# A change to a kernel

A Trainium2 kernel in raw Bass. Each change is traced through the code before it is run; then its result is given, and at the end why.

## The inputs

From the reference program:

~~~python
kernel_name = 'mk_decoder_preln_d1_seqx_r4_1d4873'
~~~

The reference program's inputs, by name, type and shape:

~~~text
x: float32 [8, 256, 256]
ctx_1024: float32 [8, 256, 256]
L0_attn_W_K: float32 [256, 256]
L0_attn_W_V: float32 [256, 256]
L0_attn_W1: float32 [64, 256]
L0_attn_W2: float32 [256, 64]
L0_attn_m1: float32 [64, 256]
L0_attn_m2: float32 [256, 64]
L0_xattn_Wq: float32 [256, 256]
L0_xattn_bq: float32 [256]
L0_xattn_Wk: float32 [256, 256]
L0_xattn_bk: float32 [256]
L0_xattn_Wv: float32 [256, 256]
L0_xattn_bv: float32 [256]
L0_ffn_Wqkv: float32 [6, 256, 3072]
L0_ffn_q_scale: float32 [6, 64]
L0_ffn_k_scale: float32 [6, 64]
L0_ffn_Wo: float32 [6, 1024, 256]
L0_ffn_ln_g: float32 [6, 256]
L0_ffn_ln_b: float32 [6, 256]
L0_ffn_W1: float32 [6, 256, 1364]
L0_ffn_b1: float32 [6, 1364]
L0_ffn_W2: float32 [6, 682, 256]
L0_ffn_b2: float32 [6, 256]
~~~

## The kernel

This version passes the check below. Parts that the changes do not touch are left out, as marked.

~~~python
import concourse.bass as bass
from concourse import mybir
from contextlib import ExitStack
FP32 = mybir.dt.float32
FP32R = mybir.dt.float32r
ALU = mybir.AluOpType
ACT = mybir.ActivationFunctionType
AXIS_X = mybir.AxisListType.X
P = 128
BATCH, TOKENS, DIM = 8, 256, 256
TILES = TOKENS // P
HALVES = DIM // P
MEMORY = 64
DEPTH, HEADS, HEAD_DIM, WINDOW = 6, 16, 64, 64
INNER = HEADS * HEAD_DIM
FFN = int(DIM * 4 * 2 / 3)
FFN_TILES = (FFN + P - 1) // P
FFN_REST = FFN - (FFN_TILES - 1) * P
# ... lines 19 to 23 left out
PAIRS = HEADS // 2
GROUPS = 2
GROUP_HEADS = HEADS // GROUPS
GROUP = GROUP_HEADS * HEAD_DIM
W1_COLS = 2 * FFN + FFN_TILES * P - FFN
BAND = TILES * P
# ... lines 30 to 32 left out
WIDE_FILLS = 7
WEIGHT_PIECES = (6, 6, 4, 3, 3, 3)
# ... lines 35 to 40 stand in the diff
    2: [("unit", 1, 3), ("rotate", 1, 2), ("turn", 1, 0)],
    3: [("rotate", 1, 3), ("project_out", 0), ("turn", 1, 1)],
# ... lines 43 to 49 left out
    11: [("value", 0), ("rotate", 0, 3), ("turn", 0, 1), ("unit", 0, 4), ("low", 0)],
    12: [("value", 1), ("down", 0), ("turn", 0, 2), ("low", 1)],
    13: [("value", 2), ("down", 1), ("turn", 0, 3), ("low", 2)],
# ... lines 53 to 64 stand in the diff
for _tick in range(HEADS):
    for _item in SCHEDULE[_tick]:
# ... lines 67 to 69 left out
def wait(eng, semaphore, value):
    if not isinstance(value, int) or value > 0:
        eng.wait_ge(semaphore, value)
def wait_apart(eng, semaphore, value, passed):
    eng.wait_ge(semaphore, value)
# ... lines 75 to 85 stand in the diff
        if isinstance(self.n, int) and HEADS * self.n + t - lag < 0:
            return None
        if not self.attend and t >= lag:
            return None
        return HEADS * self.n + t - lag
    def dense(self, t):
        for item in SCHEDULE[t]:
            kind = item[0]
            if kind in ("unit", "rotate", "turn"):
                if (self.late if item[1] else self.early):
                    yield item
            elif kind == "input":
                if self.early:
# ... lines 99 to 114 stand in the diff
                  switch="ffn", next_batch=1, ffn_batch=BATCH - 1))
    last = DEPTH - 1
    with eng.Fori(1, BATCH - 1) as b:
        slot(Slot(last * BATCH + b, last, next_batch=b + 1, ffn_batch=b - 1))
# ... lines 119 to 125 stand in the diff
        self.D = D
        self.qkv = two("w_qkv", [P, HALVES, 3, GROUPS, GROUP])
        self.out = two("w_out", [P, PAIRS, DIM])
        self.up = two("w_up", [P, HALVES, W1_COLS])
# ... lines 130 to 143 stand in the diff
        if blk < 2:
            return [[(s[:, k, c], self.qkv[0][:, k, c, blk, :], self.qkv[1][:, k, c, blk, :])] for k in range(HALVES) for c in range(3)]
        if blk == 2:
            return [[(s[:, k:k + 2], self.out[0][:, k:k + 2], self.out[1][:, k:k + 2])] for k in range(0, PAIRS, 2)]
        if blk < 5:
            pieces = []
            for a in range(0, FFN, 2 * P):
                b = min(a + 2 * P, FFN)
                at = FFN if blk == 3 else 0
                pieces.append([(s[:, :, a:b], self.up[0][:, :, at + a:at + b], self.up[1][:, :, at + a:at + b])])
            return pieces
# ... lines 155 to 188 stand in the diff
            return ctx.enter_context(nc.sbuf_tensor(name, shape, dt))
        def sem(name):
            return ctx.enter_context(nc.semaphore(name))
# ... lines 192 to 246 left out
        def _(sp):
            for k in range(QUAD):
                sp.dma_start(x[k][:], as_tiles(D["x"][k])).then_inc(x_in[0], 16)
            sp.dma_start(T["ident"][:], D["ident"]).then_inc(weights_in, 16)
            sp.dma_start(T["mask"][:], D["mask"]).then_inc(weights_in, 16)
            for dst, src in ((wk_mem, "mem_wk"), (w1t_mem, "mem_w1t"), (wq, "cross_wq"), (wk, "cross_wk"), (wv, "cross_wv")):
                sp.dma_start(dst[:], D[src].rearrange("(k p) n -> p k n", p=P)).then_inc(weights_in, 16)
            sp.dma_start(w2t_mem[:], D["mem_w2t"]).then_inc(weights_in, 16)
            sp.dma_start(bqk[:], D["cross_bqk"]).then_inc(weights_in, 16)
            sp.dma_start(bv[:], D["cross_bv"].broadcast_to([P, DIM])).then_inc(weights_in, 16)
            def load_context(k):
                sp.dma_start(ctxT[k % QUAD][:], D["ctxT"][k].rearrange("(k p) t -> p k t", p=P)).then_inc(ctx_in, 16)
            for k in range(QUAD):
                load_context(k)
# ... lines 261 to 273 stand in the diff
                    sp.dma_start(as_tiles(D["x2"][k]), x[k][:]).then_inc(x2_stored, 16)
                for j in range(QUAD):
                    k = i * QUAD + j
                    sp.wait_ge(normed, ln_index(i, 2, j) + 1)
                    sp.dma_start(as_tiles(D["y"][k]), y[j][:]).then_inc(y_stored, 16)
            sp.wait_ge(x2_stored, BATCH * 16)
            sp.wait_ge(y_stored, BATCH * 16)
# ... lines 281 to 355 left out
        def _(act):
            for i in range(QUADS):
                for j in range(QUAD):
# ... lines 359 to 365 stand in the diff
                for j in range(QUAD):
                    act.wait_ge(kv_ready, i * (2 * QUAD) + j + 1)
# ... lines 368 to 370 left out
                    last.then_inc(k_out, 1)
                for j in range(QUAD):
# ... lines 373 to 379 stand in the diff
                        act.wait_ge(y_stored, i * (16 * QUAD))
                    for m in range(HALVES):
                        last = act.activation(qT[j][:, m, :], bank[j][0][:, m, :], ACT.Identity, bias=bqk[:, m:m + 1])
                    last.then_inc(q_out, 1)
                for j in range(QUAD):
                    act.wait_ge(shift, i * QUAD + j + 1)
                    for t in range(TILES):
                        last = act.activation(pr[j][:, t, :], bank[j][1][:, t, :], ACT.Exp, bias=nb[j][:, t:t + 1],
# ... lines 388 to 394 stand in the diff
        @block.gpsimd
        def _(pool):
# ... lines 397 to 400 left out
            for i, s in LN_ORDER:
                for j in range(QUAD):
                    k = ln_index(i, s, j)
                    wait_apart(pool, moments, k + 1, passed)
                    pool.tensor_scalar(mv[j][:, :, 1], mv[j][:, :, 1], EPS, None, ALU.add).then_inc(pool_step, 1)
                    pool.wait_ge(pool_step, k + 2)
# ... lines 407 to 413 stand in the diff
            dve.tensor_copy(hidden_w[:], bank[0][1][:, :, 0:MEMORY]).then_inc(folded, 1)
# ... lines 415 to 434 left out
            for i in range(QUADS):
# ... lines 436 to 445 left out
                for j in range(QUAD):
# ... lines 447 to 450 left out
                    dve.tensor_scalar(nb[j][:], mx[j][:], -(DIM ** -0.5), None, ALU.mult).then_inc(shift, 1)
# ... lines 452 to 465 left out
def layers(nc, T, D, W):
    with ExitStack() as ctx:
        def sb(name, shape, dt=FP32):
            return ctx.enter_context(nc.sbuf_tensor(name, shape, dt))
        def sem(name):
            return ctx.enter_context(nc.semaphore(name))
        w_qkv, w_out, w_up, w_down = W.qkv, W.out, W.up, W.down
# ... lines 473 to 501 left out
        project = [ctx.enter_context(nc.psum_tensor(f"project{i}", [P, GROUP], FP32)) for i in range(2)]
        score = [ctx.enter_context(nc.psum_tensor(f"score{i}", [P, GROUP], FP32)) for i in range(2)]
        turned = ctx.enter_context(nc.psum_tensor("turned", [P, GROUP], FP32))
# ... lines 505 to 511 stand in the diff
        filled, act_read, dve_read = sem("filled"), sem("act_read"), sem("dve_read")
# ... lines 513 to 518 left out
        attn_projected, acc_read, shifted = sem("attn_projected"), sem("acc_read"), sem("shifted")
        ln_stated, ln_moments, ln_root, ln_done = sem("ln_stated"), sem("ln_moments"), sem("ln_root"), sem("ln_done")
        ln_floor = sem("ln_floor")
        wide_filled, wide_read = sem("wide_filled"), sem("wide_read")
        xn_high, xn_low = sem("xn_high"), sem("xn_low")
        h_high, h_low, h_used, res_ready = sem("h_high"), sem("h_low"), sem("h_used"), sem("res_ready")
# ... lines 525 to 532 left out
        def turn_fill(m, g, u):
# ... lines 534 to 544 stand in the diff
                wait(sp, parts_ready, layer * (BATCH * ROTATIONS))
                sp.dma_start(tables[:], D["rope"]).then_inc(tables_loaded, 16)
            def load_scales(layer):
                wait(sp, tables_built, layer)
                sp.dma_start(qk_scales[:], D["qk_scales"][layer].rearrange("(a b c) -> a b c", a=2, b=2).unsqueeze(0)
                             .broadcast_to([P, 2, 2, HEAD_DIM // 2])).then_inc(scales_loaded, 16)
            def load_mid(m, g):
                sp.wait_ge(act_read, unit_fill(m, g, 5))
                cols = slice(g * GROUP, (g + 1) * GROUP)
                sp.dma_start(v_mid[0:WINDOW, cols], v[WINDOW:P, 0, cols]).then_inc(mid_loaded, 16)
                sp.dma_start(v_mid[WINDOW:P, cols], v[0:WINDOW, 1, cols]).then_inc(mid_loaded, 16)
            def load_params(layer):
# ... lines 557 to 562 stand in the diff
                if s.early:
                    wait(sp, filled, n * FILLS + 2)
                    sp.dma_start(y_in[:], as_tiles(D["y"][s.next_batch])).then_inc(y_loaded, 16)
                if isinstance(n, int) and n == -1:
                    load_tables(0)
                    load_scales(0)
                    load_params(0)
# ... lines 570 to 575 stand in the diff
                    wait(sp, acc_read, f * 2 + 1 + 1)
                    if s.last:
                        sp.wait_ge(res_ready, f)
                    else:
                        wait(sp, xn_low, f + 1)
                    sp.dma_start(xn[1:SHIFT_WIDE + 1, :, P:DIM], res[0:SHIFT_WIDE, :, P:DIM]).then_inc(shifted, 16)
                    sp.dma_start(xn[SHIFT_WIDE + 1:P, :, P:DIM], res[SHIFT_WIDE:P - 1, :, P:DIM]).then_inc(shifted, 16)
                    sp.dma_start(xn[0:1, 1, P:DIM], res[P - 1:P, 0, P:DIM]).then_inc(shifted, 16)
# ... lines 584 to 610 stand in the diff
            PASSES = ((0, 0), (1, 0), (0, 1))
            def bank_free(x, m):
# ... lines 613 to 618 left out
                wait(pe, act_read, step * FILLS + y)
                if y <= DVE_READS:
                    wait(pe, dve_read, step * DVE_READS + y)
            def dense(s, item):
                n, kind = s.n, item[0]
# ... lines 624 to 632 left out
                elif kind == "unit":
                    g, u = item[1:]
# ... lines 635 to 641 stand in the diff
                    x = 2 + 10 * g + UNIT_AT[g][u]
# ... lines 643 to 648 left out
                elif kind == "turn":
# ... lines 650 to 655 left out
                    for p in range(4):
                        cols = slice(p * P, (p + 1) * P)
                        if u % 2:
                            last = pe.transpose(bank[:, cols], with_cos[:, u, cols], ident[:])
                        else:
                            pe.matmul(bank[:, cols], with_cos[:, u, cols], ident[:], start=True, stop=False, is_transpose=True)
                            last = pe.matmul(bank[:, cols], with_sin[:, u, cols], ident[:], start=False, stop=True, is_transpose=True)
                    last.then_inc(filled, 1)
# ... lines 664 to 670 stand in the diff
                        for a, w in PASSES:
                            last = pe.matmul(acc[:, t, :], oT[a][:, p, t * P:(t + 1) * P], w_out[w][:, p, :],
                                             start=(p == 0 and (a, w) == PASSES[0]), stop=(p == PAIRS - 1 and (a, w) == PASSES[-1]))
                    if t == TILES - 1:
                        last.then_inc(attn_projected, 1)
                elif kind == "norm_turn":
                    pe.wait_ge(ln_done, f + 1)
                    wait(pe, wide_read, f * WIDE_FILLS + 1)
# ... lines 679 to 681 left out
                    last.then_inc(wide_filled, 1)
                elif kind in ("gate", "value"):
# ... lines 684 to 691 stand in the diff
                        for h in range(HALVES):
                            for a, w in PASSES:
                                last = pe.matmul(wide[:, k, :], w_up[w][:, h, col:col + P], xnT[a][:, h, :],
                                                 start=(h == 0 and (a, w) == PASSES[0]), stop=(h == HALVES - 1 and (a, w) == PASSES[-1]))
                    last.then_inc(wide_filled, 1)
# ... lines 697 to 703 stand in the diff
                        j = 2 * i + k
                        rows = P if j < FFN_TILES - 1 else FFN_REST
# ... lines 706 to 710 left out
                    last.then_inc(h_used, 1)
            def pair_scores(s, t, H):
# ... lines 713 to 715 left out
                wait(pe, scores_masked, H)
                sides = [slice(HEAD_DIM * side, HEAD_DIM * side + HEAD_DIM) for side in range(2)]
                pe.sem_inc(passed, 1)
# ... lines 719 to 725 left out
            def turn_pair(t, H):
                pe.wait_ge(probs_scaled, H + 1)
                wait(pe, probsT_copied, H - 1)
# ... lines 729 to 733 left out
            def pair_mix(n, t, H, Q):
# ... lines 735 to 738 left out
                wait(pe, out_split, Q)
# ... lines 740 to 743 left out
                for o, cols, pT in sides:
                    pe.matmul(o[:, P:P + WINDOW], v_mid[:, cols], pT[:, P:P + WINDOW], start=True, stop=True)
                for o, cols, pT in sides:
# ... lines 747 to 752 stand in the diff
                        pair_scores(s, t, s.head(t, 0))
                    if t % 2 == 0 and s.head(t, 4) is not None:
                        pair_mix(s.n, (t - 4) % HEADS, s.head(t, 4), s.n * PAIRS + (t - 4) // 2)
                    if t % 2 == 1 and s.head(t, 2) is not None:
                        turn_pair((t - 2) % HEADS, s.head(t, 2))
                    for item in s.dense(t):
                        dense(s, item)
            pe.sem_inc(h_used, 1)
            run_slots(pe, slot)
        @block.scalar
        def _(act):
            def dense(s, item):
                n, kind = s.n, item[0]
                f = n - 1
                if kind == "input":
                    m = n + 1
                    for h in range(HALVES):
                        act.wait_ge(filled, m * FILLS + h + 1)
                        act.copy(xT[0][:, h, h:h + TOKENS], project[h][:, 0:TOKENS]).then_inc(act_read, 1)
                elif kind == "unit":
# ... lines 773 to 776 left out
                    if u < 4:
# ... lines 778 to 782 left out
                        act.copy(with_cos[:, u, :], bank[:]).then_inc(act_read, 1)
                    else:
                        wait(act, mixed, m * HEADS - HEADS + GROUP_HEADS * (g + 1) if not (isinstance(m, int) and m == 0) else 0)
                        act.copy(v[:, u - 4, g * GROUP:(g + 1) * GROUP], bank[:]).then_inc(act_read, 1)
                elif kind == "turn":
# ... lines 788 to 792 left out
                    dst = (kT if u % 2 else qT)[:, 4 * g:4 * g + 4, (u // 2) * P:(u // 2 + 1) * P]
                    act.copy(dst, bank[:].rearrange("p (a b) -> p a b", a=4)).then_inc(act_read, 1)
                elif kind == "norm_turn":
                    act.wait_ge(wide_filled, f * WIDE_FILLS + 1)
                    act.wait_ge(params_loaded, s.layer * 32 + 32)
                    at = 2 * FFN_TILES
# ... lines 799 to 804 left out
                elif kind == "gate":
                    i = item[1]
                    act.wait_ge(wide_filled, f * WIDE_FILLS + 2 + i)
                    if i == 0:
                        wait(act, h_low, f * 3 + 1)
# ... lines 810 to 814 left out
                elif kind == "value":
                    i = item[1]
                    act.wait_ge(wide_read, f * WIDE_FILLS + 5 + i + 1)
                    wait(act, h_used, f * 3 + i + 1)
                    if i < 2:
                        act.copy(hT[0][:], gates[:, 2 * i:2 * i + 2, :]).then_inc(h_high, 1)
                    else:
                        act.copy(hT[0][:, 0, :], gates[:, 4, :])
                        act.copy(hT[0][0:FFN_REST, 1, :], gates[0:FFN_REST, 5, :]).then_inc(h_high, 1)
            def slot(s):
                if isinstance(s.n, int) and s.n == -1:
                    act.wait_ge(cleared, 2)
                for t in range(HEADS):
                    H = s.head(t, 2)
                    if H is not None and t % 2 == 1:
                        act.wait_ge(probs_turned, H + 1)
                        wait(act, mixed, H - 1)
                        act.copy(probsT[:].rearrange("p a b -> p (a b)"), turned[:]).then_inc(probsT_copied, 2)
                    H = s.head(t, 4)
                    if H is not None and t % 2 == 0:
                        pair = ((t - 4) % HEADS) // 2
                        act.wait_ge(mixed, H + 2)
                        if pair == 0:
                            wait(act, attn_projected, s.n)
                        act.copy(oT[0][:, pair, :], mix[:, pair % 2, :]).then_inc(out_high, 1)
                    H = s.head(t, 0)
                    if H is not None:
                        act.wait_ge(scores_masked, H + 1)
                        for i in range(TILES):
                            cols = slice(i * P, (i + 1) * P)
                            last = act.activation(probs[:, t % 4, cols], probs[:, t % 4, cols], ACT.Exp,
                                                  bias=shift[:, t % 2, i:i + 1], scale=-1.0, accum_out=sums[:, t % 4, i:i + 1])
# ... lines 847 to 855 stand in the diff
            pool.memset(xn[0:1, 0, P:DIM], 0.0).then_inc(row_cleared, 1)
            for part in range(2):
                pool.memset(xT[part][:].bitcast(FP32), 0.0).then_inc(cleared, 1)
            def dense(s, item):
                n, kind = s.n, item[0]
                f = n - 1
                if kind == "rotate":
# ... lines 863 to 865 left out
                    if u % 2 == 0:
                        wait(pool, scores_masked, m * HEADS - HEADS + GROUP_HEADS * (g + 1) if not (isinstance(m, int) and m == 0) else 0)
# ... lines 868 to 884 left out
                elif kind == "norm_turn":
                    wait_apart(pool, xn_low, f + 1 + 1, passed)
                    if not s.last:
                        pool.memset(xn[0:1, 0, P:DIM], 0.0).then_inc(row_cleared, 1)
                    pool.wait_ge(params_loaded, s.layer * 32 + 32)
                    add = pool.tensor_tensor(res[:], res[:], b_down[:].unsqueeze(1).broadcast_to([P, TILES, DIM]), ALU.add)
                    if s.last:
                        add.then_inc(bias_added, 1)
                        pool.wait_ge(bias_added, s.ffn_batch + 1)
                        pool.wait_ge(x2_loaded, s.ffn_batch * 16 + 16)
                        add = pool.tensor_tensor(res[:], res[:], xn[:], ALU.add)
                        add.then_inc(x2_added, 1)
                        pool.wait_ge(x2_added, s.ffn_batch + 1)
                        pool.sem_inc(res_ready, 1)
                        pool.memset(xn[0:1, 0, P:DIM], 0.0).then_inc(row_cleared, 1)
                    else:
                        add.then_inc(res_ready, 1)
            def slot(s):
# ... lines 903 to 908 stand in the diff
            def build_tables(layer):
                dve.wait_ge(scales_loaded, layer * 16 + 16)
                dve.wait_ge(tables_loaded, layer * 16 + 16)
                for part in range(2):
                    scale = qk_scales[:, part].unsqueeze(1).broadcast_to([P, TILES, 2, HEAD_DIM // 2])
                    for k, sc in ((0, scale), (1, scale[:, :, ::-1, :])):
                        last = dve.tensor_tensor(tables[:, 2 * part + k].rearrange("p t (a b) -> p t a b", a=2),
                                                 tables[:, 2 * part + k].rearrange("p t (a b) -> p t a b", a=2), sc, ALU.mult)
                last.then_inc(tables_built, 1)
                dve.wait_ge(tables_built, layer + 1)
            def dense(s, item):
                n, kind = s.n, item[0]
                f = n - 1
                if kind == "input":
                    m = n + 1
                    for h in range(HALVES):
                        dve.wait_ge(act_read, m * FILLS + h + 1)
                        dve.tensor_tensor(xT[1][:, h, h:h + TOKENS], project[h][:, 0:TOKENS], xT[0][:, h, h:h + TOKENS].bitcast(FP32),
                                          ALU.subtract).then_inc(dve_read, 1)
                elif kind == "rotate":
# ... lines 929 to 935 left out
                    def table(k):
# ... lines 937 to 945 left out
                    dve.tensor_tensor(heads(with_cos[:, u, :]), heads(with_cos[:, u, :]), table(2 * c), ALU.mult).then_inc(parts_ready, 1)
# ... lines 947 to 984 left out
                elif kind == "low":
# ... lines 986 to 989 left out
                    else:
                        dve.tensor_tensor(hT[1][:, 0, :], gates[:, 4, :], hT[0][:, 0, :].bitcast(FP32), ALU.subtract)
                        dve.tensor_tensor(hT[1][0:FFN_REST, 1, :], gates[0:FFN_REST, 5, :], hT[0][0:FFN_REST, 1, :].bitcast(FP32),
                                          ALU.subtract).then_inc(h_low, 1)
                elif kind == "residual":
                    dve.wait_ge(h_used, f * 3 + 3 + 1)
                    dve.wait_ge(res_ready, f + 1)
                    dve.tensor_tensor(res[:], acc[:], res[:], ALU.add).then_inc(acc_read, 1)
            def slot(s):
                if isinstance(s.n, int) and s.n == -1:
                    build_tables(0)
                for t in range(HEADS):
                    h4 = (t - 1) % 4
                    before = s.head(t, 1)
                    if before is not None:
                        dve.wait_ge(exp_done, before + 1)
                        dve.reciprocal(inv_sums[:, h4, :], sums[:, h4, :]).then_inc(sums_inverted, 1)
                    H = s.head(t, 0)
                    if H is not None:
                        if t % GROUP_HEADS == 0:
                            dve.wait_ge(rotated, s.n * ROTATIONS + 4 * (t // GROUP_HEADS) + 4)
                        dve.wait_ge(scores_ready, H + 1)
                        wait(dve, probs_turned, H - 3)
                        dve.sem_inc(passed, 1)
                        for i, (a, b) in enumerate(((0, P), (P, BAND))):
                            last = dve.tensor_tensor_reduce(out=probs[:, t % 4, a:b], in0=score[t % 2][:, a:b], in1=mask[:, a:b],
                                                            scale=query_scale[:, i, t:t + 1], scalar=3e38, op0=ALU.add, op1=ALU.min,
                                                            accum_out=shift[:, t % 2, i:i + 1])
                        last.then_inc(scores_masked, 1)
                    if before is not None:
                        dve.wait_ge(sums_inverted, before + 1)
                        for i, (a, b) in enumerate(((0, P), (P, BAND))):
                            last = dve.tensor_scalar(probs[:, h4, a:b], probs[:, h4, a:b], inv_sums[:, h4, i:i + 1], None, ALU.mult)
                        last.then_inc(probs_scaled, 1)
                    if t % 2 == 0 and s.head(t, 4) is not None:
                        pair = ((t - 4) % HEADS) // 2
                        dve.wait_ge(out_high, s.n * PAIRS + (t - 4) // 2 + 1)
                        dve.tensor_tensor(oT[1][:, pair, :], mix[:, pair % 2, :], oT[0][:, pair, :].bitcast(FP32),
# ... lines 1028 to 1037 stand in the diff
def decoder_kernel(nc, D):
    with ExitStack() as ctx:
        T = {
            "ident": ctx.enter_context(nc.sbuf_tensor("ident", [P, P], FP32)),
            "mask": ctx.enter_context(nc.sbuf_tensor("mask", [P, BAND], FP32)),
            "half": ctx.enter_context(nc.sbuf_tensor("half", [P, GROUP_HEADS], FP32)),
        }
        W = Weights(nc, ctx, D)
# ... lines 1046 to 1068 left out
def kernel(**inputs):
# ... lines 1070 to 1072 left out
    a = {k: np.asarray(v) for k, v in inputs.items()}
    def columns(rows):
        tiles = (rows.shape[1] + P - 1) // P
# ... lines 1076 to 1081 stand in the diff
        "ctxT": a["ctx_1024"].transpose(0, 2, 1),
        "mem_wk": a["L0_attn_W_K"],
        "mem_w1t": a["L0_attn_W1"].T,
        "mem_w2t": a["L0_attn_W2"].T,
        "cross_wq": a["L0_xattn_Wq"],
        "cross_wk": a["L0_xattn_Wk"],
# ... lines 1088 to 1097 stand in the diff
        "qk_scales": np.concatenate([a["L0_ffn_q_scale"], a["L0_ffn_k_scale"]], axis=1),
    }
    arrays.update(shape_constants())
    arrays = {k: np.ascontiguousarray(v) for k, v in arrays.items()}
    nc = bacc.Bacc("TRN2", target_bir_lowering=False, num_devices=1)
# ... lines 1103 to 1108 stand in the diff
    r = run_bass_kernel_spmd(nc, [{f"in_{name}": v for name, v in arrays.items()}], core_ids=[0])
    return r.results[0]["out"]
~~~

## The check

Each version is built for the chip and then run in the instruction-level simulator with its race detector on. The run must end, and the outputs must be finite and agree with the reference within bounds. A version can fail by a data race, a semaphore race, a deadlock, NaN or inf, wrong values, a read of memory that it has not written, or a refusal by the build. The simulator fills memory that was never written with NaN and refuses most reads of bytes that still belong to an earlier tile. The race detector takes semaphore waits and drains, with what follows from them, as order. Queue order serves between TensorE's matmuls and transposes, except in the row-tile case below; on another engine it does not order a compute instruction's write after an earlier compute instruction's read, whatever the distance. It also counts as data races, when nothing orders them, two engines on one PSUM bank and 32-partition quadrant, reads included; two matmuls from different row tiles of one tiling mode into one bank and quadrant; and two Pool instructions in which different Q7 cores both read or both write the same 16 partitions, the cores being counted from each operand's start partition. A wait on an engine's compute instruction covers its earlier compute instructions. Most reads of SBUF or PSUM bytes last written under another tensor's name are refused, padding included.

## Change 1, to the kernel above

~~~diff
--- before.py
+++ after.py
@@ -35,6 +35,12 @@
 LAYER_PIECES = sum(WEIGHT_PIECES)
 PIECES_UPTO = [sum(WEIGHT_PIECES[:blk]) for blk in range(len(WEIGHT_PIECES) + 1)]
 WEIGHT_LOADS = (32, 64, 80, 112, 112, 144)
+LAYER_COLS = (HALVES * 3 * GROUP, HALVES * 3 * GROUP, PAIRS * DIM, HALVES * FFN, HALVES * FFN, FFN_TILES * DIM)
+COLS_UPTO = [sum(LAYER_COLS[:blk]) for blk in range(len(LAYER_COLS) + 1)]
+SLOT_CHUNKS, CHUNK_PIECES = 2, 2
+LAYER_CHUNKS = SLOT_CHUNKS * (BATCH - 2)
+CHUNK = COLS_UPTO[-1] // LAYER_CHUNKS
+PIECE = CHUNK // CHUNK_PIECES
 SCHEDULE = {
     0: [("unit", 1, 0)],
     1: [("rotate", 1, 0), ("unit", 1, 1), ("rotate", 1, 1), ("unit", 1, 2)],
@@ -53,12 +59,8 @@
     14: [("down", 2)],
     15: [("unit", 0, 5), ("residual",)],
 }
-SPLITS = {
-    "projections": {0: [(0, 0), (0, 1)], 3: [(0, 2), (0, 3)], 4: [(0, 4), (0, 5)],
-                    8: [(1, 0)], 9: [(1, 1)], 11: [(1, 2)], 12: [(1, 3)], 13: [(1, 4)], 14: [(1, 5)]},
-    "ffn": {7: [(2, 0), (2, 1)], 8: [(2, 2), (2, 3)], 11: [(3, 0), (3, 1)], 12: [(3, 2)], 13: [(4, 0), (4, 1)],
-            14: [(4, 2), (5, 0)], 15: [(5, 1), (5, 2)]},
-}
+SPLIT_HIGH = {3: [(0, 0), (0, 1)], 12: [(1, 0)], 13: [(1, 1)]}
+SPLIT_LOW = {4: [(0, 0), (0, 1)], 14: [(1, 0)], 15: [(1, 1)]}
 TABLES_TICK = 6
 SHIFT_WIDE = 112
 UNIT_AT, TRANSPOSE_AT = [{}, {}], [{}, {}]
@@ -75,11 +77,12 @@
     eng.sem_inc(passed, 1)
 class Slot:
     def __init__(self, n, layer=0, attend=True, ffn=True, late=True, early=True,
-                 late_layer=None, early_layer=None, switch=None, next_batch=None, ffn_batch=None):
+                 late_layer=None, early_layer=None, switch=None, next_batch=None, ffn_batch=None, chunk=None):
         self.n, self.layer, self.attend, self.ffn, self.late, self.early = n, layer, attend, ffn, late, early
         self.late_layer = layer if late_layer is None else late_layer
         self.early_layer = layer if early_layer is None else early_layer
         self.switch = switch
+        self.chunk = chunk
         self.last = isinstance(layer, int) and layer == DEPTH - 1
         self.next_batch, self.ffn_batch = next_batch, ffn_batch
     def head(self, t, lag):
@@ -99,16 +102,14 @@
                     yield item
             elif self.ffn:
                 yield item
-    def splits(self, t):
-        return SPLITS.get(self.switch, {}).get(t, [])
-def run_slots(eng, slot, before_layer=None):
+    def splits(self, table, t):
+        return table.get(t, []) if self.chunk is not None else []
+def run_slots(eng, slot):
     slot(Slot(-1, attend=False, ffn=False, late=False, next_batch=0))
     slot(Slot(0, ffn=False, next_batch=1))
     with eng.Fori(0, DEPTH - 1) as layer:
-        if before_layer:
-            before_layer(layer)
         with eng.Fori(1, BATCH - 1) as b:
-            slot(Slot(layer * BATCH + b, layer, next_batch=b + 1, ffn_batch=b - 1))
+            slot(Slot(layer * BATCH + b, layer, next_batch=b + 1, ffn_batch=b - 1, chunk=(b - 1) * SLOT_CHUNKS))
         slot(Slot(layer * BATCH + (BATCH - 1), layer, early_layer=layer + 1, switch="projections",
                   next_batch=0, ffn_batch=BATCH - 2))
         slot(Slot(layer * BATCH + BATCH, layer, late_layer=layer + 1, early_layer=layer + 1,
@@ -119,7 +120,7 @@
     slot(Slot(STEPS - 1, last, early=False, ffn_batch=BATCH - 2))
     slot(Slot(STEPS, last, attend=False, late=False, early=False, ffn_batch=BATCH - 1))
 class Weights:
-    STAGING = HALVES * 3 * GROUP
+    STAGING = (SLOT_CHUNKS + 1) * CHUNK
     def __init__(self, nc, ctx, D):
         def two(name, shape):
             return [ctx.enter_context(nc.sbuf_tensor(f"{name}{part}", shape, FP32R)) for part in range(2)]
@@ -130,14 +131,18 @@
         self.down = two("w_down", [P, FFN_TILES, DIM])
         self.staging = ctx.enter_context(nc.sbuf_tensor("staging", [P, self.STAGING], FP32))
         self.loaded, self.high, self.low = (ctx.enter_context(nc.semaphore(name)) for name in ("w_loaded", "w_high", "w_low"))
+        self.raw_loaded, self.chunk_high, self.chunk_low = (ctx.enter_context(nc.semaphore(name))
+                                                            for name in ("raw_loaded", "chunk_high", "chunk_low"))
+        self.chunk_stored = ctx.enter_context(nc.semaphore("chunk_stored"))
+        self.fetched = [ctx.enter_context(nc.semaphore(f"w_fetched{blk}")) for blk in range(len(LAYER_COLS))]
     def staged(self, blk):
         if blk < 2:
-            return self.staging[:].rearrange("p (k c n) -> p k c n", k=HALVES, c=3)
+            return self.staging[:, 0:HALVES * 3 * GROUP].rearrange("p (k c n) -> p k c n", k=HALVES, c=3)
         if blk == 2:
             return self.staging[:, 0:PAIRS * DIM].rearrange("p (k n) -> p k n", k=PAIRS)
         if blk == 5:
             return self.staging[:, 0:FFN_TILES * DIM].rearrange("p (k n) -> p k n", k=FFN_TILES)
-        at = 0 if blk == 3 else self.STAGING - HALVES * FFN
+        at = 0 if blk == 3 else HALVES * FFN
         return self.staging[:, at:at + HALVES * FFN].rearrange("p (k n) -> p k n", k=HALVES)
     def split_views(self, blk):
         s = self.staged(blk)
@@ -155,34 +160,73 @@
         pieces = [[(s[:, k:k + 2], self.down[0][:, k:k + 2], self.down[1][:, k:k + 2])] for k in (0, 2)]
         return pieces + [[(s[0:rows, k], self.down[0][0:rows, k], self.down[1][0:rows, k])
                           for k, rows in ((FFN_TILES - 2, P), (FFN_TILES - 1, FFN_REST))]]
-    def stage(self, sp, blk, layer):
+    def stage(self, sp, blk):
         if blk != 4:
-            wait(sp, self.low, layer * LAYER_PIECES + PIECES_UPTO[4 if blk == 5 else blk])
+            wait(sp, self.low, PIECES_UPTO[4 if blk == 5 else blk])
         dst = self.staged(blk)
         if blk < 2:
-            src = self.D["w_qkv"][layer].rearrange("(k p) (c g n) -> k p c g n", p=P, c=3, g=GROUPS)
+            src = self.D["w_qkv"].rearrange("(k p) (c g n) -> k p c g n", p=P, c=3, g=GROUPS)
             for k in range(HALVES):
                 sp.dma_start(dst[:, k], src[k, :, :, blk, :]).then_inc(self.loaded, 16)
         elif blk == 2:
-            sp.dma_start(dst, self.D["w_out"][layer].rearrange("(k p) n -> p k n", p=P)).then_inc(self.loaded, 16)
+            sp.dma_start(dst, self.D["w_out"].rearrange("(k p) n -> p k n", p=P)).then_inc(self.loaded, 16)
         elif blk < 5:
             cols = slice(FFN, 2 * FFN) if blk == 3 else slice(0, FFN)
-            sp.dma_start(dst, self.D["w_up"][layer][:, cols].rearrange("(k p) n -> p k n", p=P)).then_inc(self.loaded, 16)
+            sp.dma_start(dst, self.D["w_up"][:, cols].rearrange("(k p) n -> p k n", p=P)).then_inc(self.loaded, 16)
         else:
             full = (FFN_TILES - 1) * P
             sp.dma_start(dst[:, 0:FFN_TILES - 1],
-                         self.D["w_down"][layer][0:full, :].rearrange("(k p) n -> p k n", p=P)).then_inc(self.loaded, 16)
-            sp.dma_start(dst[0:FFN_REST, FFN_TILES - 1], self.D["w_down"][layer][full:FFN, :]).then_inc(self.loaded, 16)
-    def split_high(self, act, blk, piece, layer):
-        act.wait_ge(self.loaded, layer * WEIGHT_LOADS[-1] + WEIGHT_LOADS[blk])
+                         self.D["w_down"][0:full, :].rearrange("(k p) n -> p k n", p=P)).then_inc(self.loaded, 16)
+            sp.dma_start(dst[0:FFN_REST, FFN_TILES - 1], self.D["w_down"][full:FFN, :]).then_inc(self.loaded, 16)
+    def split_high(self, act, blk, piece):
+        act.wait_ge(self.loaded, WEIGHT_LOADS[blk])
         for raw, high, _ in self.split_views(blk)[piece]:
             last = act.copy(high, raw)
         last.then_inc(self.high, 1)
-    def split_low(self, dve, blk, piece, layer):
-        dve.wait_ge(self.high, layer * LAYER_PIECES + PIECES_UPTO[blk] + piece + 1)
+    def split_low(self, eng, blk, piece):
+        eng.wait_ge(self.high, PIECES_UPTO[blk] + piece + 1)
         for raw, high, low in self.split_views(blk)[piece]:
-            last = dve.tensor_tensor(low, raw, high.bitcast(FP32), ALU.subtract)
+            last = eng.tensor_tensor(low, raw, high.bitcast(FP32), ALU.subtract)
         last.then_inc(self.low, 1)
+    def chunk_views(self, h, piece=None):
+        a, b = (0, CHUNK) if piece is None else (piece * PIECE, (piece + 1) * PIECE)
+        return self.staging[:, h * CHUNK + a:h * CHUNK + b], self.staging[:, SLOT_CHUNKS * CHUNK + a:SLOT_CHUNKS * CHUNK + b]
+    def chunk_at(self, layer, chunk, h):
+        return layer * LAYER_CHUNKS + chunk + h
+    def load_chunk(self, sp, layer, chunk, h):
+        wait(sp, self.chunk_stored, self.chunk_at(layer, chunk, 0) * 32 + 1)
+        sp.dma_start(self.chunk_views(h)[0], self.D["w_next"][layer][:, chunk + h, :]).then_inc(self.raw_loaded, 16)
+    def chunk_split_high(self, act, layer, chunk, h, piece):
+        if piece == 0:
+            act.wait_ge(self.raw_loaded, self.chunk_at(layer, chunk, 0) * 16 + SLOT_CHUNKS * 16)
+            act.wait_ge(self.chunk_stored, self.chunk_at(layer, chunk, h) * 32 + 1)
+        raw, high = self.chunk_views(h, piece)
+        act.copy(high.bitcast(FP32R), raw).then_inc(self.chunk_high, 1)
+    def chunk_split_low(self, pool, layer, chunk, h, piece):
+        pool.wait_ge(self.chunk_high, self.chunk_at(layer, chunk, h) * CHUNK_PIECES + piece + 1)
+        raw, high = self.chunk_views(h, piece)
+        pool.tensor_tensor(raw.bitcast(FP32R), raw, high, ALU.subtract).then_inc(self.chunk_low, 1)
+    def store_chunk(self, sp, layer, chunk, h):
+        raw, high = self.chunk_views(h)
+        sp.wait_ge(self.chunk_high, self.chunk_at(layer, chunk, h) * CHUNK_PIECES + CHUNK_PIECES)
+        sp.dma_start(self.D["w_parts"][layer, 0][:, chunk + h, :], high.bitcast(FP32R)).then_inc(self.chunk_stored, 16)
+        sp.wait_ge(self.chunk_low, self.chunk_at(layer, chunk, h) * CHUNK_PIECES + CHUNK_PIECES)
+        sp.dma_start(self.D["w_parts"][layer, 1][:, chunk + h, :], raw.bitcast(FP32R)).then_inc(self.chunk_stored, 16)
+    def fetch(self, sp, blk, layer):
+        sp.wait_ge(self.chunk_stored, layer * (LAYER_CHUNKS * 32) + LAYER_CHUNKS * 32 + 1)
+        for part in range(2):
+            cols = self.D["w_parts"][layer, part].rearrange("p c n -> p (c n)")[:, COLS_UPTO[blk]:COLS_UPTO[blk + 1]]
+            if blk < 2:
+                dst = self.qkv[part][:, :, :, blk, :]
+                cols = cols.rearrange("p (k c n) -> p k c n", k=HALVES, c=3)
+            elif blk == 2:
+                dst, cols = self.out[part][:], cols.rearrange("p (k n) -> p k n", k=PAIRS)
+            elif blk < 5:
+                dst = self.up[part][:, :, FFN:2 * FFN] if blk == 3 else self.up[part][:, :, 0:FFN]
+                cols = cols.rearrange("p (k n) -> p k n", k=HALVES)
+            else:
+                dst, cols = self.down[part][:], cols.rearrange("p (k n) -> p k n", k=FFN_TILES)
+            sp.dma_start(dst, cols).then_inc(self.fetched[blk], 16)
 def front(nc, T, D, W):
     with ExitStack() as ctx:
         def sb(name, shape, dt=FP32):
@@ -261,13 +305,13 @@
             for k in range(QUAD, BATCH):
                 sp.dma_start(x[k][:], as_tiles(D["x"][k])).then_inc(x_in[1], 16)
             for blk in range(len(WEIGHT_PIECES) - 1):
-                W.stage(sp, blk, 0)
+                W.stage(sp, blk)
             for i in range(QUADS):
                 if i > 0:
                     sp.wait_ge(kv_ready, i * (2 * QUAD))
                     for j in range(QUAD):
                         load_context(i * QUAD + j)
-                    W.stage(sp, len(WEIGHT_PIECES) - 1, 0)
+                    W.stage(sp, len(WEIGHT_PIECES) - 1)
                 for j in range(QUAD):
                     k = i * QUAD + j
                     sp.wait_ge(cross_added, k + 1)
@@ -359,7 +403,7 @@
                     act.wait_ge(turned, (i * 2 + 0) * QUAD + j + 1)
                     act.copy(xnT[j][:], bank[j][0][:]).then_inc(turned_out, 1)
                 for piece in range(WEIGHT_PIECES[3 * i]):
-                    W.split_high(act, 3 * i, piece, 0)
+                    W.split_high(act, 3 * i, piece)
                 for j in range(QUAD):
                     act.wait_ge(hid_ready, i * QUAD + j + 1)
                     act.activation(hidT[j][:], bank[j][1][0:MEMORY, 0, :], ACT.Gelu).then_inc(hid_act, 1)
@@ -373,7 +417,7 @@
                     act.wait_ge(turned, (i * 2 + 1) * QUAD + j + 1)
                     act.copy(xnT[j][:], bank[j][0][:]).then_inc(turned_out, 1)
                 for piece in range(WEIGHT_PIECES[1 + 3 * i]):
-                    W.split_high(act, 1 + 3 * i, piece, 0)
+                    W.split_high(act, 1 + 3 * i, piece)
                 for j in range(QUAD):
                     act.wait_ge(q_ready, i * QUAD + j + 1)
                     if i > 0:
@@ -388,7 +432,7 @@
                                               scale=DIM ** -0.5, accum_out=sm[j][:, t:t + 1])
                     last.then_inc(probs, 1)
                 for piece in range(WEIGHT_PIECES[2 + 3 * i]):
-                    W.split_high(act, 2 + 3 * i, piece, 0)
+                    W.split_high(act, 2 + 3 * i, piece)
                 for j in range(QUAD):
                     act.wait_ge(probs_turned, i * QUAD + j + 1)
                     act.copy(prT[j][:], bank[j][0][:]).then_inc(probs_out, 1)
@@ -407,7 +451,7 @@
                     pool.tensor_tensor(rstd[j][:], mv[j][:, :, 1], T["half"][:, 0:TILES], ALU.pow).then_inc(root, 1)
                 for blk in {(0, 0): (0,), (0, 1): (1, 2), (0, 2): (3,), (1, 1): (4, 5)}.get((i, s), ()):
                     for piece in range(WEIGHT_PIECES[blk]):
-                        W.split_low(pool, blk, piece, 0)
+                        W.split_low(pool, blk, piece)
         @block.vector
         def _(dve):
             dve.wait_ge(folded_ready, 1)
@@ -505,7 +549,7 @@
         mix = ctx.enter_context(nc.psum_tensor("mix", [P, 2, TOKENS], FP32))
         wide = ctx.enter_context(nc.psum_tensor("wide", [P, 2, TOKENS], FP32))
         acc = ctx.enter_context(nc.psum_tensor("acc", [P, TILES, DIM], FP32))
-        w_low = W.low
+        w_fetched = W.fetched
         params_loaded, scales_loaded, tables_built = sem("params_loaded"), sem("scales_loaded"), sem("tables_built")
         cleared, mid_loaded = sem("cleared"), sem("mid_loaded")
         y_loaded, res_loaded, y_stored = sem("y_loaded"), sem("res_loaded"), sem("y_stored")
@@ -534,11 +578,11 @@
             return m * FILLS + (2 + 10 * g + TRANSPOSE_AT[g][u])
         def rotation(m, g, u):
             return m * ROTATIONS + (4 * g + u + 1)
-        def last_use(blk, piece, layer):
+        def last_use(blk, layer):
             m = layer * BATCH
             return [(filled, m * FILLS - FILLS + (2 + UNIT_AT[0][5])), (filled, m * FILLS - FILLS + (12 + UNIT_AT[1][5])),
-                    (attn_projected, m), (wide_filled, m * WIDE_FILLS - WIDE_FILLS + 2 + piece),
-                    (wide_filled, m * WIDE_FILLS - WIDE_FILLS + 5 + piece), (h_used, m * 3 - 3 + piece + 1 + 1)][blk]
+                    (attn_projected, m), (wide_filled, m * WIDE_FILLS - WIDE_FILLS + 4),
+                    (wide_filled, m * WIDE_FILLS), (h_used, m * 3 + 1)][blk]
         @block.sync
         def _(sp):
             def load_tables(layer):
@@ -557,6 +601,9 @@
                 wait(sp, acc_read, layer * (2 * BATCH) + 1)
                 sp.dma_start(params[:], D["params"][layer]).then_inc(params_loaded, 16)
                 sp.dma_start(b_down[:], D["b_down"][layer].unsqueeze(0).broadcast_to([P, DIM])).then_inc(params_loaded, 16)
+            def fetch(blk, layer):
+                sp.wait_ge(*last_use(blk, layer + 1))
+                W.fetch(sp, blk, layer)
             def slot(s):
                 n = s.n
                 f = n - 1
@@ -570,6 +617,12 @@
                 if s.ffn:
                     wait(sp, y_stored, f * 16 + 1)
                     sp.dma_start(res[:], as_tiles(D["y"][s.ffn_batch])).then_inc(res_loaded, 16)
+                if s.chunk is not None:
+                    for h in range(SLOT_CHUNKS):
+                        W.load_chunk(sp, s.layer, s.chunk, h)
+                if s.switch == "projections":
+                    fetch(0, s.layer)
+                    load_scales(s.layer + 1)
                 if s.switch == "projections":
                     load_tables(s.layer + 1)
                 if s.ffn:
@@ -584,27 +637,32 @@
                 if s.late:
                     load_mid(n, 1)
                 if s.switch == "projections":
-                    W.stage(sp, 1, s.layer + 1)
-                    W.stage(sp, 2, s.layer + 1)
+                    fetch(1, s.layer)
                 if s.switch == "ffn":
-                    W.stage(sp, 3, s.layer + 1)
-                    W.stage(sp, 4, s.layer + 1)
-                    W.stage(sp, 5, s.layer + 1)
+                    fetch(2, s.layer)
+                if s.chunk is not None:
+                    W.store_chunk(sp, s.layer, s.chunk, 0)
+                if s.switch == "ffn":
+                    fetch(3, s.layer)
+                    fetch(4, s.layer)
                 if s.ffn and s.last:
                     sp.wait_ge(xn_low, f + 1 + 1)
                     sp.dma_start(xn[:], as_tiles(D["x2"][s.ffn_batch])).then_inc(x2_loaded, 16)
                 if s.early:
                     load_mid(n + 1, 0)
+                if s.chunk is not None:
+                    W.store_chunk(sp, s.layer, s.chunk, 1)
                 if s.ffn:
                     wait(sp, acc_read, f * 2 + 2 + 1)
                     sp.dma_start(as_tiles(D["out" if s.last else "y"][s.ffn_batch]), res[:]).then_inc(y_stored, 16)
                 if s.switch == "ffn":
+                    fetch(5, s.layer)
                     load_params(s.layer + 1)
-            def before_layer(layer):
-                W.stage(sp, 0, layer + 1)
-                load_scales(layer + 1)
             sp.sem_inc(y_stored, 1)
-            run_slots(sp, slot, before_layer)
+            sp.sem_inc(W.chunk_stored, 1)
+            for blk in range(len(LAYER_COLS)):
+                sp.sem_inc(W.fetched[blk], 1)
+            run_slots(sp, slot)
             sp.wait_ge(y_stored, STEPS * 16 + 1)
         @block.tensor
         def _(pe):
@@ -635,7 +693,7 @@
                     m = n if g else n + 1
                     c, t = (u % 2, u // 2) if u < 4 else (2, u - 4)
                     if u == 0:
-                        pe.wait_ge(w_low, (s.late_layer if g else s.early_layer) * LAYER_PIECES + PIECES_UPTO[g + 1])
+                        pe.wait_ge(w_fetched[g], (s.late_layer if g else s.early_layer) * 32 + 1)
                         if g == 0:
                             pe.wait_ge(act_read, m * FILLS + 2)
                             pe.wait_ge(dve_read, m * DVE_READS + 2)
@@ -664,7 +722,7 @@
                 elif kind == "project_out":
                     t = item[1]
                     if t == 0:
-                        pe.wait_ge(w_low, s.layer * LAYER_PIECES + PIECES_UPTO[3])
+                        pe.wait_ge(w_fetched[2], s.layer * 32 + 1)
                         pe.wait_ge(out_split, f * PAIRS + PAIRS)
                         wait(pe, acc_read, f * 2 + 1)
                     for p in range(PAIRS):
@@ -684,8 +742,10 @@
                     i = item[1]
                     x = 2 + i if kind == "gate" else 5 + i
                     if x == 2:
-                        pe.wait_ge(w_low, s.layer * LAYER_PIECES + PIECES_UPTO[5])
+                        pe.wait_ge(w_fetched[3], s.layer * 32 + 1)
                         pe.wait_ge(xn_low, f + 1 + 1)
+                    elif x == 5:
+                        pe.wait_ge(w_fetched[4], s.layer * 32 + 1)
                     pe.wait_ge(wide_read, f * WIDE_FILLS + x - 1 + 1)
                     for k in range(2):
                         col = (2 * i + k) * P + (FFN if kind == "gate" else 0)
@@ -697,7 +757,7 @@
                 elif kind == "down":
                     i = item[1]
                     if i == 0:
-                        pe.wait_ge(w_low, s.layer * LAYER_PIECES + PIECES_UPTO[6])
+                        pe.wait_ge(w_fetched[5], s.layer * 32 + 1)
                         pe.wait_ge(acc_read, f * 2 + 1 + 1)
                     pe.wait_ge(h_low, f * 3 + i + 1 + 1)
                     for k in range(2):
@@ -747,6 +807,7 @@
                     pe.matmul(o[:, P + WINDOW:TOKENS], v[:, 1, cols], pT[:, P + WINDOW:TOKENS], start=True, stop=True).then_inc(mixed, 1)
             def slot(s):
                 if isinstance(s.n, int) and s.n == -1:
+                    pe.wait_ge(W.low, LAYER_PIECES)
                     pe.wait_ge(cleared, 2)
                 for t in range(HEADS):
                     if t % 2 == 0 and s.head(t, 0) is not None:
@@ -847,9 +908,8 @@
                         last.then_inc(exp_done, 1)
                     for item in s.dense(t):
                         dense(s, item)
-                    for blk, piece in s.splits(t):
-                        act.wait_ge(*last_use(blk, piece, s.layer + 1))
-                        W.split_high(act, blk, piece, s.layer + 1)
+                    for h, piece in s.splits(SPLIT_HIGH, t):
+                        W.chunk_split_high(act, s.layer, s.chunk, h, piece)
             run_slots(act, slot)
         @block.gpsimd
         def _(pool):
@@ -903,6 +963,8 @@
                 for t in range(HEADS):
                     for item in s.dense(t):
                         dense(s, item)
+                    for h, piece in s.splits(SPLIT_LOW, t):
+                        W.chunk_split_low(pool, s.layer, s.chunk, h, piece)
             run_slots(pool, slot)
         @block.vector
         def _(dve):
@@ -1028,10 +1090,6 @@
                                           ALU.subtract).then_inc(out_split, 1)
                     for item in s.dense(t):
                         dense(s, item)
-                    for blk, piece in s.splits(t):
-                        W.split_low(dve, blk, piece, s.layer + 1)
-                    if s.switch == "projections" and t == TABLES_TICK:
-                        build_tables(s.layer + 1)
             for semaphore in (acc_read, xn_low, wide_read, h_low):
                 dve.sem_inc(semaphore, 1)
             run_slots(dve, slot)
@@ -1076,6 +1134,15 @@
         padded = np.zeros((rows.shape[0], tiles * P), rows.dtype)
         padded[:, :rows.shape[1]] = rows
         return padded.reshape(rows.shape[0], tiles, P).transpose(0, 2, 1)
+    def next_weights(qkv, out, up, down):
+        layers = len(qkv)
+        qkv = qkv.reshape(layers, HALVES, P, 3, GROUPS, GROUP).transpose(0, 2, 4, 1, 3, 5).reshape(layers, P, COLS_UPTO[2])
+        out = out.reshape(layers, PAIRS, P, DIM).transpose(0, 2, 1, 3).reshape(layers, P, LAYER_COLS[2])
+        up = up.reshape(layers, HALVES, P, 2, FFN).transpose(0, 2, 3, 1, 4)[:, :, ::-1].reshape(layers, P, 2 * HALVES * FFN)
+        padded = np.zeros((layers, FFN_TILES * P, DIM), down.dtype)
+        padded[:, :FFN] = down
+        down = padded.reshape(layers, FFN_TILES, P, DIM).transpose(0, 2, 1, 3).reshape(layers, P, LAYER_COLS[5])
+        return np.concatenate([qkv, out, up, down], axis=2).reshape(layers, P, LAYER_CHUNKS, CHUNK)
     b1 = a["L0_ffn_b1"]
     arrays = {
         "x": a["x"],
@@ -1088,10 +1155,11 @@
         "cross_wv": a["L0_xattn_Wv"],
         "cross_bqk": np.concatenate([columns(a["L0_xattn_bq"][None])[0], columns(a["L0_xattn_bk"][None])[0]], axis=1),
         "cross_bv": a["L0_xattn_bv"][None],
-        "w_qkv": a["L0_ffn_Wqkv"],
-        "w_out": a["L0_ffn_Wo"],
-        "w_up": a["L0_ffn_W1"],
-        "w_down": a["L0_ffn_W2"],
+        "w_qkv": a["L0_ffn_Wqkv"][0],
+        "w_out": a["L0_ffn_Wo"][0],
+        "w_up": a["L0_ffn_W1"][0],
+        "w_down": a["L0_ffn_W2"][0],
+        "w_next": next_weights(a["L0_ffn_Wqkv"][1:], a["L0_ffn_Wo"][1:], a["L0_ffn_W1"][1:], a["L0_ffn_W2"][1:]),
         "b_down": a["L0_ffn_b2"],
         "params": np.concatenate([columns(b1[:, :FFN]), columns(b1[:, FFN:]), columns(a["L0_ffn_ln_g"]),
                                   columns(a["L0_ffn_ln_b"])], axis=2),
@@ -1103,6 +1171,7 @@
     D = {name: nc.dram_tensor(f"in_{name}", v.shape, mybir.dt.from_np(v.dtype), kind="ExternalInput").ap()
          for name, v in arrays.items()}
     D["out"] = nc.dram_tensor("out", (BATCH, TOKENS, DIM), FP32, kind="ExternalOutput").ap()
+    D["w_parts"] = nc.dram_tensor("w_parts_scratch", (DEPTH - 1, 2, P, LAYER_CHUNKS, CHUNK), FP32R, kind="Internal").ap()
     for name in ("x2", "y"):
         D[name] = nc.dram_tensor(f"{name}_scratch", (BATCH, TOKENS, DIM), FP32, kind="Internal").ap()
     decoder_kernel(nc, D)
~~~

### Trace

1. The diff, in order.
- Constants: `LAYER_COLS`, `COLS_UPTO`, `SLOT_CHUNKS`, `CHUNK`, `PIECE`. `SPLITS` becomes `SPLIT_HIGH`/`SPLIT_LOW`.
- `Slot` gains `chunk`; `run_slots` loses `before_layer`.
- `Weights`: new `STAGING`, semaphores `raw_loaded`, `chunk_high`, `chunk_low`, `chunk_stored`, `fetched[6]`; blk 4 staging moves; `stage` and the splits serve layer 0 only; new `load_chunk`, chunk splits, `store_chunk`, `fetch`.
- `front`: calls lose their layer argument.
- `layers`: `last_use` per block. Sync gains chunk loads, stores and fetches, and `load_scales(s.layer + 1)` moves into the "projections" slot. PE waits change from `w_low` to `w_fetched`.
- ACT and Pool do the chunk splits. DVE loses `split_low` and also `build_tables(s.layer + 1)`.
- Host: `next_weights`, `w_next`; DRAM scratch `w_parts`.

2. Sizes. FFN = int(2730.67/4) in effect, 256·8/3 = 682; FFN_TILES = 6. `LAYER_COLS` = 3072, 3072, 2048, 1364, 1364, 1536, sum 12456. `LAYER_CHUNKS` = 2·6 = 12, so CHUNK = 1038 and PIECE = 519, both exact. STAGING = 3114 columns, against 3072 before. Blk 0 takes 3072, and blks 3 and 4 side by side take 2728. Growth is 168 bytes per partition. The sizes fit.

3. Host layout against `fetch`. The qkv transpose gives (P, group, half, c, n), so block g lies at `COLS_UPTO[g]` in (k c n) order, which the fetch rearranges the same way. `up` is reversed over its two halves, so the columns from FFN on come first as blk 3, agreeing with `FFN:2 * FFN`. The down rows are zero-padded, so the whole tile is written. The layouts agree.

4. Does the chunk chain race? b=1: `load_chunk` waits for 0·32+1 = 1, met by `sp.sem_inc(W.chunk_stored, 1)`. Two loads bring `raw_loaded` to 32; ACT waits 0·16+32. ACT's h=0 waits stored ≥ 1, its h=1 waits ≥ 33, so both stores of h=0 have landed before the high region is overwritten. The second store of h=0 is issued only after `chunk_low` ≥ 2, so Pool's read of the high part is covered too. b=2 has chunk=2: loads wait 65, which is all four stores. b=6 has chunk=10: the loads wait 321, and the layer ends at 385, which is what `fetch` waits for in layer 0. Increments from one pair of stores meet only waits on their full total. Pool's in-place subtract follows ACT's read of the same piece through `chunk_high`. The chain holds.

5. Is the staging still in use by the front when the first chunk arrives? Slot 1's `wait(sp, filled, n * FILLS + 2)` follows PE work, and PE began with `pe.wait_ge(W.low, LAYER_PIECES)`, 25 pieces. Pool's last split is therefore before the load.

6. Fetches against last uses, layer 0 (m=8). Blk 0: `filled` up to unit (0,5) of m=7, done in slot 6. Blk 2: `attn_projected` ≥ 8, reached in slot 8. Blk 3: `wide_filled` ≥ 56-7+4 = 53, the norm turn and three gates of f=7. Blk 4: ≥ 56. Blk 5: `h_used` ≥ 25, which is 24 plus the initial 1. Each consumer waits `w_fetched[...]` ≥ layer·32+1: 1 for layer 0 from `sem_inc`, 33 for layer 1 after both parts. Sync's blocking in the "ffn" slot at fetch(4) ends once the value fills are issued, and these need nothing Sync issues later. No cycle appears here.

7. The removed DVE lines. What waits went with them? `W.split_low` is replaced by Pool. But `if s.switch == "projections" and t == TABLES_TICK: build_tables(s.layer + 1)` has no successor: the DVE slot as printed calls only `build_tables(0)`, at n = -1. `build_tables` held `dve.wait_ge(tables_loaded, layer * 16 + 16)`, the wait on `scales_loaded`, the in-place scaling of `tables`, and the increment of `tables_built`.

8. Consequence in slot n=7 (layer 0, "projections", early_layer 1). Sync runs `load_scales(1)`: `tables_built` ≥ 1, met by `build_tables(0)`. It then runs `load_tables(1)`: `parts_ready` ≥ 64, reached when DVE finishes the last rotation of m=7 (`rotate` 1,3 at tick 3). The DMA then writes all of `tables`. Later in the same slot DVE does the g=0 rotations of m=8, among them `("rotate", 0, 3)` at tick 11, whose last line multiplies by `table(2 * c)`.

9. Does anything else order that read after the DMA? Question: could another chain carry the load's completion? The load increments only `tables_loaded`, and the printed waits on that semaphore are in `build_tables` alone. PE's wait `w_fetched[0]` ≥ 33 covers the fetch, a different transfer. The Trainium skill's DMA page says completion is not FIFO per issuing engine and that only the full increment says a DMA's data landed. DVE lines 929 to 935 and `table`'s body are left out; the passing code needed no wait there, as `build_tables` supplied one on the same queue. By the printed lines, no wait on `tables_loaded` orders the DVE reads of `tables` after this DMA write.

10. What follows if the run continues? Slot n=15 calls `load_scales(2)`, which waits `tables_built` ≥ 2. Only `build_tables` increments it, so it stays at 1 and Sync stops: a certain hang. Its later fetches and stores never issue, and PE stops too. Layer 1 would also use tables without the q/k scales, hence wrong values, but no output gets that far.

11. Other engines of the new work. ACT writes and Pool subtracts are all in SBUF; no PSUM is touched by Pool. FP32R destinations are bitcasts of the same 4-byte tensor. The `w_parts` reads wait for all stores of the layer.

12. Weighing. The missing `build_tables` leaves slot 7 without its wait on `tables_loaded`, and gives a certain hang in slot 15. A race there would be met eight slots earlier. The hang would come first if a left-out line orders the rotations after the load. The forecast is a data race on `tables`, with deadlock as the main alternative.

Verdict before the run: it fails with a data race (chance of passing: 2 in 100).

### Result

The version was refused by the build.

~~~text
ValueError: only gpsimd can initiate dmas that cast (dtypes that differ, or float32r to float32r), but attempted to cast in_=AP(tensor=SBTensorHandle(name='staging', shape=VecI64([128, 3114]), dtype=dt.float32r, base_partition=0, manual_sbuf_range=None, manual_base_name=None, donated_from=None), offset=2076, ap=[[3114, 128], [1, 1038]], const_val=None, runtime_checks=(), dep_tracking_offset=None) to out=AP(tensor=DRamTensorHandle(name='w_parts_scratch', shape=VecI64([5, 2, 128, 12, 1038]), dtype=dt.float32r, base_partition=0, manual_sbuf_range=None, manual_base_name=None, donated_from=None), offset=RuntimeValue(val=BinaryOp(left=RuntimeValue(val=BinaryOp(left=RuntimeValue(val=RegisterHandles(handles=(RegisterHandle(name="SP_SP_run_slots_fori_1280_i_snap_1283", engine=SP),)), min_val=0, max_val=4, guaranteed_mod_val=0, out_of_modulus=1), right=RuntimeValue(val=3188736, min_val=3188736, ma
  line 665, in _: run_slots(sp, slot)
  line 112, in run_slots: slot(Slot(layer * BATCH + b, layer, next_batch=b + 1, ffn_batch=b - 1, chunk=(b - 1) * SLOT_CHUNKS))
  line 644, in slot: W.store_chunk(sp, s.layer, s.chunk, 0)
  line 212, in store_chunk: sp.dma_start(self.D["w_parts"][layer, 0][:, chunk + h, :], high.bitcast(FP32R)).then_inc(self.chunk_stored, 16)
~~~

## Trying a fix

The message, cut inside its output offset, names the SP DMA in `store_chunk`: `staging`, offset 2076 = 2 * 1038, viewed as float32r, into float32r `w_parts_scratch`. Only gpsimd may start that cast. The second store and `fetch` match float32r likewise. An FP32 scratch and FP32 views on Sync carry the same bits, with ACT and Pool still rounding.

Step 7 found the lost `build_tables(s.layer + 1)`; it must return at `TABLES_TICK`.

Step 2 missed an overlap: blk 4 now fills columns 1364 to 2728, blk 5 fills 0 to 1536. `stage` loads blk 5 after `low` reaches `PIECES_UPTO[4]` = 19, covering blks 0 to 3 only, so 172 blk 4 columns are exposed. The old expression gives 3114 - 1364 = 1750, clear of both.

~~~diff
--- before.py
+++ after.py
@@ -143,5 +143,5 @@
         if blk == 5:
             return self.staging[:, 0:FFN_TILES * DIM].rearrange("p (k n) -> p k n", k=FFN_TILES)
-        at = 0 if blk == 3 else HALVES * FFN
+        at = 0 if blk == 3 else self.STAGING - HALVES * FFN
         return self.staging[:, at:at + HALVES * FFN].rearrange("p (k n) -> p k n", k=HALVES)
     def split_views(self, blk):
@@ -210,7 +210,7 @@
         raw, high = self.chunk_views(h)
         sp.wait_ge(self.chunk_high, self.chunk_at(layer, chunk, h) * CHUNK_PIECES + CHUNK_PIECES)
-        sp.dma_start(self.D["w_parts"][layer, 0][:, chunk + h, :], high.bitcast(FP32R)).then_inc(self.chunk_stored, 16)
+        sp.dma_start(self.D["w_parts"][layer, 0][:, chunk + h, :], high).then_inc(self.chunk_stored, 16)
         sp.wait_ge(self.chunk_low, self.chunk_at(layer, chunk, h) * CHUNK_PIECES + CHUNK_PIECES)
-        sp.dma_start(self.D["w_parts"][layer, 1][:, chunk + h, :], raw.bitcast(FP32R)).then_inc(self.chunk_stored, 16)
+        sp.dma_start(self.D["w_parts"][layer, 1][:, chunk + h, :], raw).then_inc(self.chunk_stored, 16)
     def fetch(self, sp, blk, layer):
         sp.wait_ge(self.chunk_stored, layer * (LAYER_CHUNKS * 32) + LAYER_CHUNKS * 32 + 1)
@@ -227,5 +227,5 @@
             else:
                 dst, cols = self.down[part][:], cols.rearrange("p (k n) -> p k n", k=FFN_TILES)
-            sp.dma_start(dst, cols).then_inc(self.fetched[blk], 16)
+            sp.dma_start(dst.bitcast(FP32), cols).then_inc(self.fetched[blk], 16)
 def front(nc, T, D, W):
     with ExitStack() as ctx:
@@ -1091,4 +1091,6 @@
                     for item in s.dense(t):
                         dense(s, item)
+                    if s.switch == "projections" and t == TABLES_TICK:
+                        build_tables(s.layer + 1)
             for semaphore in (acc_read, xn_low, wide_read, h_low):
                 dve.sem_inc(semaphore, 1)
@@ -1172,5 +1174,5 @@
          for name, v in arrays.items()}
     D["out"] = nc.dram_tensor("out", (BATCH, TOKENS, DIM), FP32, kind="ExternalOutput").ap()
-    D["w_parts"] = nc.dram_tensor("w_parts_scratch", (DEPTH - 1, 2, P, LAYER_CHUNKS, CHUNK), FP32R, kind="Internal").ap()
+    D["w_parts"] = nc.dram_tensor("w_parts_scratch", (DEPTH - 1, 2, P, LAYER_CHUNKS, CHUNK), FP32, kind="Internal").ap()
     for name in ("x2", "y"):
         D[name] = nc.dram_tensor(f"{name}_scratch", (BATCH, TOKENS, DIM), FP32, kind="Internal").ap()
~~~

Every new Sync transfer then joins FP32 to FP32, so the refusal should go. `tables_built` again advances once a layer, and blk 5 no longer meets blk 4 in `staging`. No space or semaphore is added. The main risk is the build or simulator refusing weights written through FP32 views before float32r matmuls, though `xT` is already cleared that way; a left-out ordering line is the lesser risk. Passing is likelier than not. Chance of passing: 72 in 100.

The patched version failed with a data race.

~~~text
RaceCondition: Single-core race (core 0)
READ(w_up0) without proper synchronization with prior op WRITE(w_up0) that updates w_fetched3 to 17, but this READ only waited on w_fetched3 >= 1. The prior op is SDMA packets on HWDGE queue of SP (qSPDynamicHW) engines 0,1,2,3,4,5,6,7,8,9,10,11,12,13,14,15 (#184 on engine 0).
Prior Instruction I-1554 :  SP DMACopy out=[dt.float32@w_up0_set+682:[[2900, 128], [1450, 2], [1, 682]], R64[SP_bcreg0_lo:SP_bcreg0_hi]] in=[dt.float32@w_parts_scratch_set:R[SP_tmp_1552][[12456, 128], [682, 2], [1, 682]], R64[SP_bcreg0_lo:SP_bcreg0_hi]] queue=qSPDynamicHW mode=Copy oob_is_err=True cce_op=AluOpType.bypass single_packet=False ant_dge_precooked=True  update:S[w_fetched3]+=16
[cut]
~~~

### A second try, on top of the first

The first cause held and the DMA refusal is gone; a race it hid now shows. The message, cut after the prior op, has `fetch(3, ...)` writing `w_up0` columns 682 to 1363 against a read that waited for `w_fetched3` >= 1, hence layer 0.

The likely reader is `("value", 2)`. With i = 2, k = 1, `col` = 640, so `w_up[w][:, h, col:col + P]` takes columns 640 to 767: 86 belong to blk 3. The change's `last_use` releases blk 3 at `m * WIDE_FILLS - WIDE_FILLS + 4` = 53, after `("gate", 2)`; value 2 is fill 56. Formerly DVE's split and `wide_read` ordered that read. Blk 3 must wait for fill 56, as blk 4 does; the gate tail ends at 1450, in padding.

~~~diff
--- before.py
+++ after.py
@@ -582,5 +582,5 @@
             m = layer * BATCH
             return [(filled, m * FILLS - FILLS + (2 + UNIT_AT[0][5])), (filled, m * FILLS - FILLS + (12 + UNIT_AT[1][5])),
-                    (attn_projected, m), (wide_filled, m * WIDE_FILLS - WIDE_FILLS + 4),
+                    (attn_projected, m), (wide_filled, m * WIDE_FILLS),
                     (wide_filled, m * WIDE_FILLS), (h_used, m * 3 + 1)][blk]
         @block.sync
~~~

The fetch of blk 3 then follows every gate and value matmul of the old layer, both parts included, and the next gates still wait for its 32 increments. No deadlock is added: `fetch(4, ...)` is next on Sync and already waits for the same count. No space is used. A further fault in later layers or stores could still be hidden, since this race came in layer 0's last slots, but the other last uses recount well. Chance of passing: 80 in 100.

The patched version passed the check.

The run confirms the patches together: they cure both faults for the check; the patched version was not run on a chip. By the printed lines, the last value tile's rows past `FFN_REST` never reach `hT`, so the race that the last patch removes touched only dropped results. Restoring `build_tables` and moving blk 4 were never tested alone. Blk 3's fetch loses its overlap with the value matmuls. "Must wait for fill 56" is too strong: narrowing the last value tile would likely do too. "Formerly DVE's split" rests partly on left-out lines.

## Why change 1 failed

The Trainium skill's DMA page decides the refusal: a float32r source is read as float32, so a float32r destination always casts, and casts belong to GpSimd. Before the change, `sp` brought these weights only into the `FP32` staging, and compute engines wrote the `FP32R` tiles.

The race has its own rule: a refill must be ordered against every instruction that reads the bytes it writes, a padded tile's tail included, even where those results are dropped.

On a chip. The build refuses this version, so no program exists and nothing reaches a chip.

The trace in hindsight. Step 11 went wrong. It passed "FP32R destinations are bitcasts of the same 4-byte tensor" for the compute engines and never asked whether a DMA on `sp` may carry that dtype.

Steps 7 to 10 found a real further fault, the lost `build_tables`, but the build is refused before it can act; the patched version calls it again. Step 12 weighed only faults of a run, so its forecast of a data race was wrong.

Step 2 closed on sizes alone and missed that blk 4 and blk 5 overlap in the staging while `stage` for blk 5 does not wait for blk 4's pieces. No run tested that alone.

Step 6 counted the norm turn and three gates as blk 3's last use and overlooked the last value tile's tail. The first try's run met a race on those weights, and it went once blk 3 waited for every value fill.

To carry over. When a change routes float32r data through a new DMA, check the dtype of both ends and the issuing engine: a float32r destination counts as a cast, allowed from gpsimd only, so a plain move on `sp` needs a float32 destination, and float32 views on both sides are what passed here. When weights are refilled by a new path, take each block's last use from the columns its matmuls read, padding included.
